# Rebalancing of the sample-load phase: K-tile evacuation moved to the Scalar engine, initial-slot gain moved to the Vector engine, token counting and next-context work reordered

A Trainium2 kernel in raw Bass, reviewed for correctness before it was run.

## The reference

~~~python
import numpy as np
import jax
import jax.numpy as jnp
def _softmax(x, axis=-1):
    return jax.nn.softmax(x, axis=axis)
def _gelu(x):
    return jax.nn.gelu(x, approximate=True)
def _silu(x):
    return jax.nn.silu(x)
def _sigmoid(x):
    return jax.nn.sigmoid(x)
def _layernorm(x, axis=-1, eps=1e-05):
    m = jnp.mean(x, axis=axis, keepdims=True)
    v = jnp.var(x, axis=axis, keepdims=True)
    return (x - m) / jnp.sqrt(v + eps)
def _scatter_add(tgt, idx, src, axis=0):
    return tgt.at[idx].add(src)
def _segment_sum(src, seg, n):
    return jax.ops.segment_sum(src, seg, n)
kernel_name = 'mk_pixart_resid_d1_seqx_r2_bda9a6'
def setup_inputs(seed: int=0):
    np.random.seed(seed)
    _w = jnp.asarray
    def _rec_inputs():
        import jax
        import jax.numpy as jnp
        _rk = jax.random.key(seed)
        x = -0.003379 + 0.9984 * jax.random.normal(jax.random.fold_in(_rk, 1), (4, 1024, 512), jnp.float32)
        _lenS = 1024 - jax.random.randint(jax.random.fold_in(_rk, 7), (4,), 0, max(1, 1024 // 4) + 1, jnp.int32)
        _lenS2 = 1024 - jax.random.randint(jax.random.fold_in(_rk, 8), (4,), 0, max(1, 1024 // 4) + 1, jnp.int32)
        cond_1024 = -0.0142567 + 1.00875 * jax.random.normal(jax.random.fold_in(_rk, 11), (4, 512), jnp.float32)
        _ctx_1024P = jax.random.normal(jax.random.fold_in(_rk, 12), (4, 16, 512), jnp.float32)
        _ctx_1024c = jax.random.dirichlet(jax.random.fold_in(_rk, 512), 0.3 * jnp.ones((16,), jnp.float32), (4, 1024))
        _ctx_1024t = jnp.einsum('bsk,bkd->bsd', _ctx_1024c, _ctx_1024P)
        _ctx_1024t = _ctx_1024t * jax.lax.rsqrt(jnp.mean(jnp.square(_ctx_1024t)) + 1e-12) * 0.953939
        ctx_1024 = -5.72187e-05 + 0.999849 * (_ctx_1024t + 0.3 * jax.random.normal(jax.random.fold_in(_rk, 612), (4, 1024, 512), jnp.float32))
        return (x, cond_1024, ctx_1024)
    x, cond_1024, ctx_1024 = _rec_inputs()
    def _L0_xcond_setup():
        import jax, jax.numpy as jnp
        import numpy as np
        B, N, K, D, T = (16, 2048, 16, 512, 3)
        EPS_ATTN = 1e-08
        LN_EPS = 1e-05
        def _ln(x, g, b):
            mu = jnp.mean(x, axis=-1, keepdims=True)
            var = jnp.mean(jnp.square(x - mu), axis=-1, keepdims=True)
            return (x - mu) * jax.lax.rsqrt(var + LN_EPS) * g + b
        key = jax.random.key(seed)
        ks = jax.random.split(key, 16)
        w = lambda k, i, o: jax.random.normal(k, (i, o), jnp.float32) * 0.02
        inp = {'x_cls': jax.random.normal(ks[0], (B, D), jnp.float32), 'x': jax.random.normal(ks[1], (B, N, D), jnp.float32), 'noise': jax.random.normal(ks[2], (B, K, D), jnp.float32), 'q_mu': jax.random.normal(ks[3], (1, 1, D), jnp.float32), 'q_logsig': jax.random.normal(ks[4], (1, 1, D), jnp.float32) * 0.02, 'lnkv_g': jnp.ones((D,), jnp.float32), 'lnkv_b': jnp.zeros((D,), jnp.float32), 'lnq_g': jnp.ones((D,), jnp.float32), 'lnq_b': jnp.zeros((D,), jnp.float32), 'lnm_g': jnp.ones((D,), jnp.float32), 'lnm_b': jnp.zeros((D,), jnp.float32), 'lnp_g': jnp.ones((D,), jnp.float32), 'lnp_b': jnp.zeros((D,), jnp.float32), 'wk': w(ks[5], D, D), 'bk': jnp.zeros((D,), jnp.float32), 'wv': w(ks[6], D, D), 'bv': jnp.zeros((D,), jnp.float32), 'wq': w(ks[7], D, D), 'bq': jnp.zeros((D,), jnp.float32), 'wu': w(ks[8], D, D), 'bu': jnp.zeros((D,), jnp.float32), 'w1': w(ks[9], D, D), 'b1': jnp.zeros((D,), jnp.float32), 'w2': w(ks[10], D, D), 'b2': jnp.zeros((D,), jnp.float32)}
        return inp
    _L0_xcond_all = _L0_xcond_setup()
    _L0_xcond_in = {k: v for k, v in _L0_xcond_all.items() if k in ('q_mu', 'q_logsig', 'lnkv_g', 'lnkv_b', 'lnq_g', 'lnq_b', 'lnm_g', 'lnm_b', 'lnp_g', 'lnp_b', 'wk', 'bk', 'wv', 'bv', 'wq', 'bq', 'wu', 'bu', 'w1', 'b1', 'w2', 'b2')}
    del _L0_xcond_all
    def _L0_ffn_setup():
        import math
        import jax, jax.numpy as jnp
        import numpy as np
        B, T, D = (4, 2048, 512)
        H = 16
        HD = D // H
        CAP = int(2048 * 0.125)
        DFF = int(D * 4 * 2 / 3)
        EPS = 1e-06
        def rmsnorm(x, g):
            return x * jax.lax.rsqrt(jnp.mean(x * x, axis=-1, keepdims=True) + EPS) * g
        key = jax.random.key(seed)
        ks = jax.random.split(key, 9)
        s = lambda k, shape: jax.random.normal(k, shape, jnp.float32) * 0.02
        return {'x': jax.random.normal(ks[0], (B, T, D), jnp.float32), 'w_router': s(ks[1], (D,)), 'W_qkv': s(ks[2], (3 * D, D)), 'W_out': s(ks[3], (D, D)), 'g1': jnp.ones((D,), jnp.float32), 'g2': jnp.ones((D,), jnp.float32), 'W1': s(ks[4], (DFF, D)), 'W2': s(ks[5], (DFF, D)), 'W3': s(ks[6], (D, DFF))}
    _L0_ffn_all = _L0_ffn_setup()
    _L0_ffn_in = {k: v for k, v in _L0_ffn_all.items() if k in ('w_router', 'W_qkv', 'W_out', 'g1', 'g2', 'W1', 'W2', 'W3')}
    del _L0_ffn_all
    return {'x': x, 'cond_1024': cond_1024, 'ctx_1024': ctx_1024, 'L0_xcond_q_mu': _L0_xcond_in['q_mu'], 'L0_xcond_q_logsig': _L0_xcond_in['q_logsig'], 'L0_xcond_lnkv_g': _L0_xcond_in['lnkv_g'], 'L0_xcond_lnkv_b': _L0_xcond_in['lnkv_b'], 'L0_xcond_lnq_g': _L0_xcond_in['lnq_g'], 'L0_xcond_lnq_b': _L0_xcond_in['lnq_b'], 'L0_xcond_lnm_g': _L0_xcond_in['lnm_g'], 'L0_xcond_lnm_b': _L0_xcond_in['lnm_b'], 'L0_xcond_lnp_g': _L0_xcond_in['lnp_g'], 'L0_xcond_lnp_b': _L0_xcond_in['lnp_b'], 'L0_xcond_wk': _L0_xcond_in['wk'], 'L0_xcond_bk': _L0_xcond_in['bk'], 'L0_xcond_wv': _L0_xcond_in['wv'], 'L0_xcond_bv': _L0_xcond_in['bv'], 'L0_xcond_wq': _L0_xcond_in['wq'], 'L0_xcond_bq': _L0_xcond_in['bq'], 'L0_xcond_wu': _L0_xcond_in['wu'], 'L0_xcond_bu': _L0_xcond_in['bu'], 'L0_xcond_w1': _L0_xcond_in['w1'], 'L0_xcond_b1': _L0_xcond_in['b1'], 'L0_xcond_w2': _L0_xcond_in['w2'], 'L0_xcond_b2': _L0_xcond_in['b2'], 'L0_ffn_w_router': _L0_ffn_in['w_router'], 'L0_ffn_W_qkv': _L0_ffn_in['W_qkv'], 'L0_ffn_W_out': _L0_ffn_in['W_out'], 'L0_ffn_g1': _L0_ffn_in['g1'], 'L0_ffn_g2': _L0_ffn_in['g2'], 'L0_ffn_W1': _L0_ffn_in['W1'], 'L0_ffn_W2': _L0_ffn_in['W2'], 'L0_ffn_W3': _L0_ffn_in['W3']}
def reference(x, cond_1024, ctx_1024, L0_xcond_q_mu, L0_xcond_q_logsig, L0_xcond_lnkv_g, L0_xcond_lnkv_b, L0_xcond_lnq_g, L0_xcond_lnq_b, L0_xcond_lnm_g, L0_xcond_lnm_b, L0_xcond_lnp_g, L0_xcond_lnp_b, L0_xcond_wk, L0_xcond_bk, L0_xcond_wv, L0_xcond_bv, L0_xcond_wq, L0_xcond_bq, L0_xcond_wu, L0_xcond_bu, L0_xcond_w1, L0_xcond_b1, L0_xcond_w2, L0_xcond_b2, L0_ffn_w_router, L0_ffn_W_qkv, L0_ffn_W_out, L0_ffn_g1, L0_ffn_g2, L0_ffn_W1, L0_ffn_W2, L0_ffn_W3):
    import jax
    import jax.numpy as jnp
    def _L0_xcond_ref(x_cls, x, noise, q_mu, q_logsig, lnkv_g, lnkv_b, lnq_g, lnq_b, lnm_g, lnm_b, lnp_g, lnp_b, wk, bk, wv, bv, wq, bq, wu, bu, w1, b1, w2, b2):
        import jax, jax.numpy as jnp
        import numpy as np
        B, N, K, D, T = (16, 2048, 16, 512, 3)
        EPS_ATTN = 1e-08
        LN_EPS = 1e-05
        def _ln(x, g, b):
            mu = jnp.mean(x, axis=-1, keepdims=True)
            var = jnp.mean(jnp.square(x - mu), axis=-1, keepdims=True)
            return (x - mu) * jax.lax.rsqrt(var + LN_EPS) * g + b
        scale = D ** (-0.5)
        x_in = _ln(x, lnkv_g, lnkv_b)
        k = x_in @ wk + bk
        v = x_in @ wv + bv
        slots = q_mu + jnp.exp(q_logsig) * noise
        for _ in range(T):
            prev = slots
            q = _ln(slots, lnq_g, lnq_b) @ wq + bq
            logits = jnp.einsum('bnd,bkd->bnk', k, q) / scale
            attn = jax.nn.softmax(logits, axis=-1) + EPS_ATTN
            attn = attn / jnp.sum(attn, axis=1, keepdims=True)
            upd = jnp.einsum('bnk,bnd->bkd', attn, v)
            slots = upd @ wu + bu + prev
            h = _ln(slots, lnm_g, lnm_b) @ w1 + b1
            slots = jax.nn.gelu(h, approximate=False) @ w2 + b2 + slots
            slots = _ln(slots + x_cls[:, None, :], lnp_g, lnp_b)
        return slots
    def _L0_ffn_ref(x, w_router, W_qkv, W_out, g1, g2, W1, W2, W3):
        import math
        import jax, jax.numpy as jnp
        import numpy as np
        B, T, D = (4, 2048, 512)
        H = 16
        HD = D // H
        CAP = int(2048 * 0.125)
        DFF = int(D * 4 * 2 / 3)
        EPS = 1e-06
        def rmsnorm(x, g):
            return x * jax.lax.rsqrt(jnp.mean(x * x, axis=-1, keepdims=True) + EPS) * g
        Bq, Tq, Dq = x.shape
        scores = x @ w_router
        _, idx = jax.lax.top_k(scores, CAP)
        x_sel = jnp.take_along_axis(x, idx[:, :, None], axis=1)
        h = rmsnorm(x_sel, g1)
        qkv = (h @ W_qkv.T).reshape(Bq, CAP, 3, H, HD)
        q, k, v = jnp.moveaxis(qkv, 2, 0)
        att = jnp.einsum('bqhd,bkhd->bhqk', q, k) / math.sqrt(HD)
        mask = jnp.triu(jnp.ones((CAP, CAP), bool), 1)
        att = jnp.where(mask, -jnp.inf, att)
        att = jax.nn.softmax(att, axis=-1)
        o = jnp.einsum('bhqk,bkhd->bqhd', att, v).reshape(Bq, CAP, Dq)
        x_attn = o @ W_out.T
        h2 = rmsnorm(x_sel + x_attn, g2)
        x_ff = jax.nn.silu(h2 @ W1.T) * (h2 @ W2.T) @ W3.T
        x_proc = x_sel + x_attn + x_ff
        out = x.at[jnp.arange(Bq)[:, None], idx].set(x_proc)
        return out
    x = x + _L0_xcond_ref(cond_1024, ctx_1024, _layernorm(x, axis=-1), L0_xcond_q_mu, L0_xcond_q_logsig, L0_xcond_lnkv_g, L0_xcond_lnkv_b, L0_xcond_lnq_g, L0_xcond_lnq_b, L0_xcond_lnm_g, L0_xcond_lnm_b, L0_xcond_lnp_g, L0_xcond_lnp_b, L0_xcond_wk, L0_xcond_bk, L0_xcond_wv, L0_xcond_bv, L0_xcond_wq, L0_xcond_bq, L0_xcond_wu, L0_xcond_bu, L0_xcond_w1, L0_xcond_b1, L0_xcond_w2, L0_xcond_b2)
    x = x + _L0_ffn_ref(_layernorm(x, axis=-1), L0_ffn_w_router, L0_ffn_W_qkv, L0_ffn_W_out, L0_ffn_g1, L0_ffn_g2, L0_ffn_W1, L0_ffn_W2, L0_ffn_W3)
    return x
_drawn_inputs = setup_inputs
def setup_inputs(seed=0):
    import zlib
    import numpy as np
    out = dict(_drawn_inputs(seed))
    spreads = {'L0_xcond_lnkv_g': (1.0, 0.2),
     'L0_xcond_lnkv_b': (0.0, 0.334),
     'L0_xcond_lnq_g': (1.0, 0.573),
     'L0_xcond_lnq_b': (0.0, 0.8),
     'L0_xcond_lnm_g': (1.0, 0.6),
     'L0_xcond_lnm_b': (0.0, 0.8),
     'L0_xcond_lnp_g': (1.0, 0.2),
     'L0_xcond_lnp_b': (0.0, 0.1),
     'L0_xcond_bk': (0.0, 0.271),
     'L0_xcond_bv': (0.0, 0.267),
     'L0_xcond_bq': (0.0, 0.8),
     'L0_xcond_bu': (0.0, 0.1),
     'L0_xcond_b1': (0.0, 0.431),
     'L0_xcond_b2': (0.0, 0.1),
     'L0_ffn_g1': (1.0, 0.6),
     'L0_ffn_g2': (1.0, 0.6)}
    factors = {'L0_xcond_q_logsig': 7.656, 'L0_ffn_W1': 3.47, 'L0_ffn_W2': 3.365, 'L0_ffn_W3': 3.37}
    for name, (base, spread) in spreads.items():
        noise = np.random.default_rng([zlib.crc32(name.encode()), seed]).standard_normal(out[name].shape)
        drawn = base * np.exp(spread * noise) if base else spread * noise
        out[name] = jnp.asarray(drawn.astype(out[name].dtype))
    for name, factor in factors.items():
        out[name] = (out[name] * factor).astype(out[name].dtype)
    return out
~~~

## The kernel before

This version passed the check below.

Parts that the change does not touch are left out, as marked.

~~~python
import concourse.bass as bass
from concourse import mybir
import numpy as np
B, S, D, P = 4, 1024, 512, 128
C = D // P
NT = S // P
ROUNDS = 3
EPS_ATTN = 1e-8
LN_EPS = 1e-5
RMS_EPS = 1e-6
LOGIT_SCALE = 1.0 / (D ** -0.5)
CAP = 256
QT = CAP // P
H, HD = 16, 32
DFF = 1365
FC = -(-DFF // P)
HALF = B * CAP // 2
HT = HALF // P
AHEAD = 4
RING = 4
SKIP = 1.0e6
NEG = -1.0e30
# ... lines 23 to 25 left out
ALU = mybir.AluOpType
ACT = mybir.ActivationFunctionType
AX = mybir.AxisListType
BASE = 16512
KB = 1024
def build(nc, a):
    sems = {}
    def sem(name):
        if name not in sems:
            sems[name] = nc.alloc_semaphore(name)
# ... lines 36 to 38 left out
    def scratch(name, shape, dt=f32):
        return nc.dram_tensor(name, shape, dt, kind="Internal").ap()
# ... lines 41 to 53 left out
    OP = 128 * KB
# ... lines 55 to 63 left out
    OR = OP + 56 * KB
# ... lines 65 to 73 left out
    OS = OR + 19 * KB
# ... lines 75 to 97 left out
    esum = small("esum", [P, NT])
    rinv = small("rinv", [P, NT])
    rcol = small("rcol", [P, NT])
    score = small("score", [P, NT])
    cnt = small("cnt", [P, NT, 3])
    rank = small("rank", [P, NT])
    over = small("over", [P, NT])
    idx = small("idx", [P, NT], i32)
    tokf = small("tokf", [P, NT])
    tokf2 = small("tokf2", [P, NT])
    toki = small("toki", [P, NT], i32)
    row_off = small("row_off", [P, 1])
    tok_off = small("tok_off", [P, 1])
    COLS = ["gkv", "bkv", "bk", "gq", "bql", "bq", "bv", "gm", "bm", "b1"]
    cols = {k: small(f"col_{k}", [P, C]) for k in COLS}
    kb, vb, uu, r1, b1p = (small(f"col_{k}", [P, C]) for k in ("kb", "vb", "uu", "r1", "b1p"))
    assert BASE + small_at[0] <= 229368, small_at[0]
    WST = ["wkT", "wqT", "wvT", "wu", "wq", "wk", "wv", "w1f", "w2f"]
    wst = {k: at(f"st_{k}", [P, C, D], 48 * KB + 8 * KB * i) for i, k in enumerate(WST)}
    foldf = at("foldf", [P, D], 120 * KB)
    prow = at("prow", [1, 8, D], OP + 32 * KB)
    pout = at("pout", [1, 3, D], OP + 48 * KB)
    c0out = small("c0out", [1, 1])
    wq = [at("wqkv_h", [P, C, 3 * D], 0, f32r), at("wqkv_l", [P, C, 3 * D], 96 * KB, f32r)]
    wo = [at("wo_h", [P, C, D], 24 * KB, f32r), at("wo_l", [P, C, D], 120 * KB, f32r)]
    vt = at("vt", [P, QT, D], 48 * KB)
    hn = at("hn", [P, QT, D], 92 * KB)
    wq_st = at("wqkv_st", [P, C, 3 * D], 32 * KB)
    wo_st = at("wo_st", [P, C, D], 56 * KB)
    prb = at("prb", [P, 3, 2, 3 * P], 52 * KB)
    yy = at("yy", [P, B * QT, D], 128 * KB)
# ... lines 129 to 155 left out
    ps = nc.alloc_psum_tensor("ps", [P, 8, 512], f32)
# ... lines 157 to 165 left out
    ALL = slice(None)
    def cut(j, n=P):
        return slice(j * n, (j + 1) * n)
    QS = 1.0 / (HD ** 0.5)
    SAMPLE = ROUNDS * NT
    SLOTS = SAMPLE + NT
    ZT = SAMPLE
    LAST = (ROUNDS - 1) * NT
    SPLITS = NT + 2
    def split_step(j, part=None):
        return j + 3 if part is None else 2 * part + j + 1
    HP = H // 2
    TL = (B - 1) * QT
    PLACE = [len(range(r, FC, RING)) for r in range(RING)]
# ... lines 180 to 205 left out
    def routed_pe(pe):
# ... lines 207 to 297 left out
        with pe.Fori(0, 2) as h:
            def up(ch):
# ... lines 300 to 307 left out
                last.then_inc(sem("up_done"), 1)
            def down(ch):
                pe.wait_ge(sem("gu_split"), h * FC + ch + 1)
                if ch == 0:
# ... lines 312 to 321 left out
    def routed_act(act, normalize, final_norm):
        A = nc.scalar
        def norm_gathered(tiles):
            for t in tiles:
                act.wait_ge(sem("nm_g"), 3 * t + 3)
# ... lines 327 to 431 left out
    def routed_dve(dve, stats, final_stats, scores, count_last):
        V = nc.vector
# ... lines 434 to 448 left out
        def masked_max(q, i):
# ... lines 450 to 454 left out
            V.scalar_tensor_tensor(m_, ps[:, b0:b0 + 2, 0:3 * P], QS,
                                   mask[:, :].rearrange("p (o k) -> p o k", o=1).to_broadcast([P, 2, 3 * P]),
                                   ALU.mult, ALU.add).then_inc(sem("masked_ready"), 1)
            dve.wait_ge(sem("masked_ready"), q * HP + i + 1)
            for t, cs in enumerate((slice(0, P), slice(P, 3 * P))):
# ... lines 460 to 540 left out
        with dve.Fori(0, 2) as h:
# ... lines 542 to 553 left out
            for ch in range(FC):
                r = ch % 2
                dve.wait_ge(sem("sil_ready"), h * FC + ch + 1)
                V.tensor_tensor(gu[:, r, :], sil[:, r, :], bank(5 + 2 * r), ALU.mult).then_inc(sem("gu_ready"), 1)
                dve.wait_ge(sem("gu_hi"), h * FC + ch + 1)
                V.tensor_tensor(guT[1][:, r, :], gu[:, r, :], guT[0][:, r, :].bitcast(f32), ALU.subtract)\
# ... lines 560 to 567 left out
    def routed_pool(pool, rstd, final_tiles, scatter):
        G = nc.gpsimd
        def gather(out, tiles, done, samples=B):
            for t in tiles:
                G.indirect_dma_start(out=out[:, t, :], out_offset=None, in_=x1_d[0:samples * S, :],
# ... lines 573 to 642 left out
    with block:
        @block.sync
        def _(sp):
            def load_rows():
                sp.dma_start(aux[:, 0, :], rows_d[0].partition_broadcast(P)).then_inc(sem("rows_in"), 16)
                sp.dma_start(rows[:, 2, :], rows_d[1].partition_broadcast(P)).then_inc(sem("rows_in"), 16)
                sp.dma_start(rows[:, 0, :], rows_d[2].partition_broadcast(P)).then_inc(sem("rows_in"), 16)
                sp.dma_start(rows[:, 1, :], a["qmu"].partition_broadcast(P)).then_inc(sem("rows_in"), 16)
                sp.dma_start(rows[:, 3, :], a["wr"].partition_broadcast(P)).then_inc(sem("rows_in"), 16)
            def load_folds(which):
                for i in which:
# ... lines 654 to 691 left out
            def turn_scores(b, more):
# ... lines 693 to 698 left out
                if more:
                    sp.wait_ge(sem("kv_done"), (b + 1) * 16 + 8)
                    sp.nop(nofuse=True)
                    sp.dma_start(score_row[:, :], score_d[b].partition_broadcast(P)).then_inc(sem("score_in"), 16)
                else:
                    sp.dma_start(aux[:, 2:4, :], score_d[b].rearrange("(r d) -> r d", r=2).partition_broadcast(P))\
                        .then_inc(sem("score_in"), 16)
            for i, k in enumerate(COLS):
                sp.dma_start(cols[k][:, :], a[k]).then_inc(sem("cols_in"), 16)
            for i, k in enumerate(("gkv_row", "bu", "b2", "qls")):
                sp.dma_start(prow[0:1, i, :], a[k].rearrange("(o d) -> o d", o=1)).then_inc(sem("prow_in"), 16)
# ... lines 710 to 722 left out
            sp.wait_ge(sem("rows_ready"), 1 + B)
            sp.wait_ge(sem("pcol_read"), 8)
            sp.dma_start(rows_d.rearrange("(o r) d -> o r d", o=1), pout[0:1, 0:3, :]).then_inc(sem("rows_out"), 16)
            sp.dma_start(cb_d.rearrange("(o b) d -> o b d", o=1), prow[0:1, 4:8, :]).then_inc(sem("rows_out"), 16)
# ... lines 727 to 751 left out
        def _(pe):
# ... lines 753 to 769 left out
            pe.wait_ge(sem("wst_c"), 4 * 16)
            col_product("wk", cols["bkv"], bank(0)[:, 0:4]).then_inc(sem("pcol"), 1)
            col_product("wv", cols["bkv"], bank(1)[:, 0:4]).then_inc(sem("pcol"), 1)
            col_product("wq", cols["bql"], bank(2)[:, 0:4]).then_inc(sem("pcol"), 1)
            col_product("w1f", cols["bm"], bank(3)[:, 0:4]).then_inc(sem("pcol"), 1)
            pe.wait_ge(sem("pcol_read"), 4)
            for w, col, bk_ in (("wkT", uu, 1), ("wu", vb, 2)):
                for e in range(C):
# ... lines 778 to 783 left out
            last.then_inc(sem("pcol"), 1)
            col_product("wqT", kb, bank(0)[:, 0:4]).then_inc(sem("pcol"), 1)
            pe.wait_ge(sem("pool_step"), 4)
            pe.wait_ge(sem("consts"), 3)
            def transposes(src, dst_bank):
                for c in range(C):
                    last = nc.tensor.transpose(bank(dst_bank)[:, cut(c)], src[:, cut(c)], ident[:, :])
                return last
            def load_sample(b, first):
                for i in range(0 if first else 2, NT):
                    ctx_transpose(b, i)
                u = 0
                if first:
                    pe.wait_ge(sem("fold_ready"), 8)
                    pe.wait_ge(sem("pcol_read"), 8)
                else:
                    pe.wait_ge(sem("folds_in0"), b * 2 * 16)
                    pe.wait_ge(sem("down_read"), AHEAD + b * SAMPLE)
                for nh in range(2):
                    pe.wait_ge(sem("lo_c"), b * NT + 4 * nh + 4)
                    for t in range(C):
                        if u >= 6:
                            pe.wait_ge(sem("kv_read"), b * 16 + u - 5)
                        for c in range(C):
                            last = mm3(pe, bank(u % 6), pair(m1, ALL, c, cut(t)),
                                       pair(zT, ALL, c, cut(nh, 512)), c == 0, c == C - 1)
                        last.then_inc(sem("kv_done"), 1)
                        u += 1
                if not first:
                    pe.wait_ge(sem("folds_in1"), b * 2 * 16)
                for i in range(NT):
                    pe.wait_ge(sem("kv_read"), b * 16 + u - 5)
                    for c in range(C):
                        last = mm3(pe, bank(u % 6), pair(zT, ALL, c, cut(i)), pair(m2, ALL, c, ALL),
                                   c == 0, c == C - 1)
                    last.then_inc(sem("kv_done"), 1)
                    u += 1
                    if i >= 5:
# ... lines 822 to 833 left out
            def slot_round(g, yc, last=False, ctx_of=None):
# ... lines 835 to 864 left out
                def update(j, part=None):
                    pe.wait_ge(sem("prob_split"), SPLITS * g + split_step(j, part))
                    if j < 6:
                        pe.wait_ge(sem("exp_done"), n8 + (6 if j < 2 else NT))
                    else:
                        pe.wait_ge(sem("upd_read"), n8 + j - 5)
# ... lines 871 to 884 left out
                CB = ((2, 3, 4, 5), (0, 1, 2, 3))
# ... lines 886 to 895 left out
                DB = (2, 3, 4, 5, 4, 5, 0, 1)
                def down(j):
                    h = j // 4
                    if j in (4, 5):
# ... lines 900 to 913 left out
                m_transpose(5); update(7); m_transpose(6)
                down(0); down(1); m_transpose(7); down(2); down(3)
                hidden(1, 0); hidden(1, 1)
                if not last:
                    z_transpose(yn, 0)
                hidden(1, 2)
                if not last:
                    z_transpose(yn, 1)
                hidden(1, 3)
                down(4)
                if not last:
                    z_transpose(yn, 2)
                down(5)
                if not last:
                    z_transpose(yn, 3)
                if ctx_of is not None:
                    ctx_transpose(ctx_of, 0)
                down(6)
                if ctx_of is not None:
                    ctx_transpose(ctx_of, 1)
                down(7)
            def rounds(b, ctx_of=None):
                with pe.Fori(0, ROUNDS - 1) as t:
                    slot_round(b * ROUNDS + t, b * ZT + t * NT)
                slot_round(b * ROUNDS + ROUNDS - 1, b * ZT + LAST, True, ctx_of)
            load_sample(0, True)
            with pe.Fori(0, B - 1) as b:
                rounds(b, b + 1)
                load_sample(b + 1, False)
            rounds(B - 1)
            routed_pe(pe)
        @block.scalar
        def _(act):
            act.wait_ge(sem("prow_in"), 16 * 5)
            nc.scalar.activation(pout[0:1, 2, :], prow[0:1, 3, :], ACT.Exp).then_inc(sem("rows_ready"), 1)
            act.wait_ge(sem("wst_d"), 16)
# ... lines 950 to 954 left out
            def load_sample(b, first):
                n8 = b * NT
                for i in range(NT):
                    act.wait_ge(sem("nm_c"), 3 * (n8 + i) + 3)
                    if i >= 2:
                        act.wait_ge(sem("tr_c"), n8 + i - 1)
                        act.wait_ge(sem("craw_ready"), n8 + i - 1)
                    elif not first:
                        act.wait_ge(sem("tr_m"), b * SAMPLE)
                    normalize("c", zbuf[:, i % 2, :], ctx[:, i, :], i).then_inc(sem("zo_c"), 1)
                    if i == 1 and first:
                        act.wait_ge(sem("w_split"), 2)
                    if i >= 1:
                        hi_transposed("c", n8, i - 1)
                hi_transposed("c", n8, NT - 1)
                if first:
                    act.wait_ge(sem("rows_in"), 5 * 16)
                def kv_hi(u):
                    act.wait_ge(sem("kv_read"), b * 16 + u + 1)
                    g = gbuf[:, u % 2, :]
                    dst = kT[0][:, u % 4, cut(u // 4, 512)] if u < 8 else v[0][:, u - 8, :]
                    nc.scalar.activation(dst, g, ACT.Copy).then_inc(sem("kv_hi"), 1)
                for u in range(NT):
                    kv_hi(u)
                    if not first and u >= 2:
                        final_norm(b - 1, u - 2)
                if not first:
                    final_norm(b - 1, 6)
                    final_norm(b - 1, 7)
                yc = b * ZT
                for j in range(NT):
                    if not first and j % 4 == 0:
                        act.wait_ge(sem(f"x1_out{j // 4}"), b * 16)
                    kv_hi(8 + j)
                    act.wait_ge(sem("nm_x"), 3 * (n8 + j) + 3)
                    if not first:
                        act.wait_ge(sem("base_ready"), (b - 1) * NT + j + 1)
                        act.wait_ge(sem("score_ready"), (b - 1) * NT + j + 1)
                    normalize("x", slots[:, j, :], tbuf[:, j % 2, :], j).then_inc(sem("x_normed"), 1)
                    if j + 2 < NT:
                        act.wait_ge(sem("x_normed"), n8 + j + 1)
                        act.nop(nofuse=True)
                        act.dma_start(tbuf[:, j % 2, :], a["x"][b, cut(j + 2), :]).then_inc(sem(f"xs_in{j % 2}"), 16)
# ... lines 998 to 1003 left out
            def z_normalize(yc, j):
                act.wait_ge(sem("nm_z"), 3 * (yc + j) + 3)
                if j >= 2:
                    act.wait_ge(sem("tr_z"), yc + j - 1)
                normalize("z", zbuf[:, j % 2, :], slots[:, j, :], j).then_inc(sem("zo_z"), 1)
            def hi_transposed(k, n, j):
                act.wait_ge(sem(f"tr_{k}"), n + j + 1)
                nc.scalar.activation(zT[0][:, :, cut(j)], bank(6 + j % 2).rearrange("p (c n) -> p c n", c=C), ACT.Copy)\
                    .then_inc(sem(f"hi_{k}"), 1)
            def prob_split_hi(act, g, j, part=None):
                n8 = g * NT
                act.wait_ge(sem("prob_ready"), n8 + (4 if part == 0 else NT))
                if j >= 2:
                    act.wait_ge(sem("upd_done"), n8 + j - 1)
# ... lines 1018 to 1020 left out
            def slot_round(g, yc, last=False):
                n8 = g * NT
                for i in range(NT):
                    act.wait_ge(sem("nb_ready"), n8 + i + 1)
                    b0 = 2 * ((i + 1) % 3)
                    nc.scalar.activation(prob[:, :, i, :], ps[:, b0:b0 + 2, :], ACT.Exp, bias=nb[:, i:i + 1],
                                         scale=LOGIT_SCALE, accum_out=esum[:, i:i + 1]).then_inc(sem("exp_done"), 1)
                    if i == 5:
                        prob_split_hi(act, g, 0, 0); prob_split_hi(act, g, 1, 0)
                def m_normalize(j):
                    act.wait_ge(sem("nm_m"), 3 * (n8 + j) + 3)
                    if j >= 2:
                        act.wait_ge(sem("tr_m"), n8 + j - 1)
                    normalize("m", zbuf[:, j % 2, :], slots[:, j, :], j).then_inc(sem("zo_m"), 1)
                CB = ((2, 3, 4, 5), (0, 1, 2, 3))
                def gelu(h, f):
# ... lines 1037 to 1075 left out
            def final_norm(b, j):
                act.wait_ge(sem("nm_f"), 3 * (b * NT + j) + 3)
                normalize("f", slots[:, j, :], stg[:, j, :], j).then_inc(sem("xn_ready"), 1)
            def rounds(b):
                with act.Fori(0, ROUNDS - 1) as t:
# ... lines 1081 to 1093 left out
        def _(dve):
            V = nc.vector
# ... lines 1096 to 1122 left out
                        dve.wait_ge(sem("ctx_in0"), 16)
                        stats("c", 0, u - 5, ctx[:, u - 5, :])
            dve.wait_ge(sem("pcol"), 4)
            for i, (dst, b) in enumerate(((kb, "bk"), (vb, "bv"), (uu, "bq"), (b1p, "b1"))):
                V.tensor_tensor(dst[:, :], bank(i)[:, 0:4], cols[b][:, :], ALU.add).then_inc(sem("pcol_read"), 1)
            dve.wait_ge(sem("prow_in"), 16 * 5)
            for b in range(B):
                V.tensor_tensor(prow[0:1, 4 + b, :], prow[0:1, 4 + b, :], prow[0:1, 2, :], ALU.add)\
                    .then_inc(sem("rows_ready"), 1)
            dve.wait_ge(sem("pcol"), 8)
            V.tensor_tensor(pout[0:1, 0, :], ps[0:1, 1, :], prow[0:1, 0, :], ALU.mult).then_inc(sem("pcol_read"), 1)
            V.tensor_tensor(pout[0:1, 1, :], ps[0:1, 2, :], prow[0:1, 1, :], ALU.add).then_inc(sem("pcol_read"), 1)
            V.tensor_copy(c0out[0:1, 0:1], ps[0:1, 3, 0:1]).then_inc(sem("pcol_read"), 1)
            V.tensor_copy(r1[:, :], bank(0)[:, 0:4]).then_inc(sem("pcol_read"), 1)
            dve.wait_ge(sem("pcol_read"), 8)
            dve.wait_ge(sem("w_hi"), 2)
            V.tensor_tensor(w2[1][:, :, :], wst["w2f"][:, :, :], w2[0][:, :, :].bitcast(f32), ALU.subtract)\
                .then_inc(sem("w_split"), 1)
            V.tensor_tensor(w1[1][:, :, :], wst["w1f"][:, :, :], w1[0][:, :, :].bitcast(f32), ALU.subtract)\
                .then_inc(sem("w_split"), 1)
            dve.wait_ge(sem("w_split"), 2)
            dve.wait_ge(sem("pool_step"), 5)
            dve.wait_ge(sem("gpbp_in"), 2 * 16)
            def lo_transposed(k, n, j):
                dve.wait_ge(sem(f"hi_{k}"), n + j + 1)
                V.tensor_tensor(zT[1][:, :, cut(j)], bank(6 + j % 2).rearrange("p (c n) -> p c n", c=C),
                                zT[0][:, :, cut(j)].bitcast(f32), ALU.subtract).then_inc(sem(f"lo_{k}"), 1)
            def z_stats(sc, yc, j):
                dve.wait_ge(sem("slots_ready"), sc + j + 1)
                stats("z", yc, j, slots[:, j, :])
            def dot_m(b, i):
# ... lines 1154 to 1156 left out
                V.tensor_tensor_reduce(out=aux[:, 1, :], in0=zbuf[:, i % 2, :], in1=aux[:, 0, :], scale=1.0,
                                       scalar=0.0, op0=ALU.mult, op1=ALU.add, accum_out=craw[:, i:i + 1])\
                    .then_inc(sem("craw_ready"), 1)
            def ctx_stats(b, i):
                dve.wait_ge(sem(f"ctx_in{i // 4}"), (b + 1) * 16)
                stats("c", b * NT, i, ctx[:, i, :])
            def load_sample(b, first):
                n8 = b * NT
                if first:
                    dve.wait_ge(sem("rows_in"), 5 * 16)
                    dve.wait_ge(sem("c0_in"), 16)
                for i in range(0 if first else 2, NT):
                    dot_m(b, i)
                    lo_transposed("c", n8, i)
                    if i + 3 < NT:
                        ctx_stats(b, i + 3)
                dve.wait_ge(sem("craw_ready"), n8 + NT)
                V.tensor_scalar(cr[:, :], craw[:, :], c0[:, 0:1], LOGIT_SCALE, ALU.add, ALU.mult)
                def kv_lo(u):
                    dve.wait_ge(sem("kv_hi"), b * 16 + u + 1)
                    hi, lo = ((t[:, u % 4, cut(u // 4, 512)] for t in kT) if u < 8 else
                              (t[:, u - 8, :] for t in v))
                    V.tensor_tensor(lo, gbuf[:, u % 2, :], hi.bitcast(f32), ALU.subtract).then_inc(sem("kv_lo"), 1)
                def kv_in(u):
                    dve.wait_ge(sem("kv_done"), b * 16 + u + 1)
                    if u >= 2:
                        dve.wait_ge(sem("kv_lo"), b * 16 + u - 1)
                    if u < 8:
                        t = u % 4
                        ins = V.tensor_scalar(gbuf[:, u % 2, :], bank(u % 6), r1[:, t:t + 1],
                                              cols["gq"][:, t:t + 1], ALU.add, ALU.mult)
                    else:
                        ins = V.tensor_tensor(gbuf[:, u % 2, :], bank(u % 6), rows[:, 2, :], ALU.add)
                    ins.then_inc(sem("kv_read"), 1)
                for u in range(NT):
                    kv_in(u)
                    if u >= 1:
                        kv_lo(u - 1)
                    if not first:
                        final_stats(b - 1, u)
                        if u >= 3:
                            scores(b - 1, u - 3, zbuf[:, 0, :])
                kv_in(8)
                kv_lo(7)
                if not first:
                    for j in range(5, NT):
                        scores(b - 1, j, zbuf[:, 0, :])
                sc, yc = b * SLOTS, b * ZT
                for j in range(NT):
                    u = 8 + j
                    if j >= 1:
                        kv_in(u)
                        if not first and j == 5:
                            for k in range(2):
                                dve.wait_ge(sem(f"base_out{k}"), b * (NT // 2 * 16))
                        kv_lo(u - 1)
                    dve.wait_ge(sem(f"xs_in{j % 2}"), (b * 4 + j // 2 + 1) * 16)
                    stats("x", n8, j, tbuf[:, j % 2, :])
                    if j >= 3:
                        z_stats(sc, yc, j - 3)
                    if not first and 3 <= j < 7:
                        if j == 3:
                            dve.wait_ge(sem("score_in"), b * 16)
                        for k in (2 * j - 6, 2 * j - 5):
                            count_tokens(b - 1, k, score_row[:, :], unread[:, :], unread_eq[:, :])
                kv_lo(15)
                lo_transposed("z", yc, 0)
                z_stats(sc, yc, 5); lo_transposed("z", yc, 1)
                z_stats(sc, yc, 6); lo_transposed("z", yc, 2)
                z_stats(sc, yc, 7); lo_transposed("z", yc, 3)
                if not first:
                    rank_tokens(b - 1)
            def count_tokens(b, j, row, junk, junk_eq):
                s_j = score[:, j:j + 1]
                n = b * 3 * NT + 3 * j
                if j:
                    dve.wait_ge(sem("counted"), n)
                    V.tensor_scalar(junk[:, 0:j * P], row[:, 0:j * P], s_j, None, ALU.is_ge, ALU.add,
                                    accum_out=cnt[:, j, 0:1]).then_inc(sem("counted"), 1)
                else:
                    V.memset(cnt[:, 0, 0:1], 0.0).then_inc(sem("counted"), 1)
                V.tensor_scalar(junk[:, j * P:S], row[:, j * P:S], s_j, None, ALU.is_gt, ALU.add,
                                accum_out=cnt[:, j, 1:2]).then_inc(sem("counted"), 1)
                V.scalar_tensor_tensor(junk_eq, row[:, cut(j)], s_j, tri[:, :], ALU.is_equal, ALU.mult,
                                       accum_out=cnt[:, j, 2:3]).then_inc(sem("counted"), 1)
            def rank_tokens(b):
# ... lines 1243 to 1255 left out
            def final_stats(b, j):
                n8 = b * NT
                dve.wait_ge(sem(f"xf_in{j // 4}"), (b + 1) * 16)
                V.tensor_tensor(stg[:, j, :], stg[:, j, :], slots[:, j, :], ALU.add).then_inc(sem("x1_ready"), 1)
                dve.wait_ge(sem("x1_ready"), n8 + j + 1)
                stats("f", n8, j, stg[:, j, :])
# ... lines 1262 to 1268 left out
            def slot_round(g, sc, yc, last=False, ctx_of=None):
# ... lines 1270 to 1288 left out
                for i in range(NT):
# ... lines 1290 to 1293 left out
                    V.scalar_tensor_tensor(tm[:, i:i + 1], mx[:, i:i + 1], LOGIT_SCALE, cr[:, i:i + 1],
                                           ALU.mult, ALU.add).then_inc(sem("mx_ready"), 1)
                    dve.wait_ge(sem("mx_ready"), 2 * (n8 + i) + 2)
                    V.tensor_tensor(nb[:, i:i + 1], cr[:, i:i + 1], tm[:, i:i + 1], ALU.subtract)\
# ... lines 1298 to 1303 left out
                def add_update(j):
                    dve.wait_ge(sem("upd_done"), n8 + j + 1)
                    V.scalar_tensor_tensor(slots[:, j, :], bank(j % 6), rcol[:, j:j + 1], slots[:, j, :],
                                           ALU.mult, ALU.add).then_inc(sem("upd_read"), 1)
                    dve.wait_ge(sem("upd_read"), n8 + j + 1)
                    stats("m", n8, j, slots[:, j, :])
                DB = (2, 3, 4, 5, 4, 5, 0, 1)
                def residual(j):
                    dve.wait_ge(sem("cb_added"), n8 + j + 1)
                    if j >= 2:
                        dve.wait_ge(sem("slots_ready"), sn + j - 1)
                    dve.wait_ge(sem("down_done"), n8 + j + 1)
                    V.tensor_tensor(tbuf[:, j % 2, :], bank(DB[j]), slots[:, j, :], ALU.add).then_inc(sem("down_read"), 1)
                    dve.wait_ge(sem("down_read"), AHEAD + n8 + j + 1)
                    stats("p", n8, j, tbuf[:, j % 2, :])
                def gained(j):
                    t = tbuf[:, j % 2, :]
                    dve.wait_ge(sem("mv_p"), 2 * (n8 + j) + 2)
                    V.scalar_tensor_tensor(t, t, mv["p"][:, j, 0:1], gp_row[:, :], ALU.subtract, ALU.mult)\
                        .then_inc(sem("gp_step"), 1)
                def new_slots(j):
                    dve.wait_ge(sem("gp_step"), n8 + j + 1)
                    dve.wait_ge(sem("nm_p"), 3 * (n8 + j) + 2)
                    V.scalar_tensor_tensor(slots[:, j, :], tbuf[:, j % 2, :], rs["p"][:, j, 0:1], bp_row[:, :],
                                           ALU.mult, ALU.add).then_inc(sem("slots_ready"), 1)
                    if not last:
                        z_stats(sn, yn, j)
# ... lines 1331 to 1354 left out
                    lo_transposed("z", yn, 1)
                residual(4); gained(4)
                if not last:
                    lo_transposed("z", yn, 2)
                residual(5); new_slots(4); gained(5)
                if not last:
                    lo_transposed("z", yn, 3)
                    residual(6); new_slots(5); gained(6)
                    residual(7); new_slots(6); gained(7)
                    new_slots(7)
                elif ctx_of is None:
                    residual(6); new_slots(5); gained(6)
                    residual(7); new_slots(6); gained(7)
                    new_slots(7)
                else:
                    ctx_stats(ctx_of, 0)
                    residual(6); new_slots(5); gained(6)
                    ctx_stats(ctx_of, 1)
                    dve.wait_ge(sem("rows_in"), (ctx_of + 1) * 5 * 16)
                    residual(7); new_slots(6); gained(7)
                    dot_m(ctx_of, 0); lo_transposed("c", ctx_of * NT, 0)
                    ctx_stats(ctx_of, 2)
                    new_slots(7)
                    ctx_stats(ctx_of, 3)
                    dot_m(ctx_of, 1); lo_transposed("c", ctx_of * NT, 1)
                    ctx_stats(ctx_of, 4)
                if last:
                    dve.wait_ge(sem("slots_ready"), sn + NT)
            def z_tail(yc):
                for j in range(4, NT):
                    lo_transposed("z", yc, j)
            def rounds(b, ctx_of=None):
                with dve.Fori(0, ROUNDS - 1) as t:
                    yc = b * ZT + t * NT
                    z_tail(yc)
                    slot_round(b * ROUNDS + t, b * SLOTS + t * NT, yc)
                z_tail(b * ZT + LAST)
                slot_round(b * ROUNDS + ROUNDS - 1, b * SLOTS + LAST, b * ZT + LAST, True, ctx_of)
            def count_last(i):
                if i < 2:
                    return
                if i == 2:
                    dve.wait_ge(sem("score_in"), B * 16)
                for j in ((i - 2,) if i < HP - 1 else (i - 2, i - 1, i)):
                    count_tokens(B - 1, j, aux[:, 2:4, :].rearrange("p r d -> p (r d)"),
# ... lines 1400 to 1409 left out
        def _(pool):
            G = nc.gpsimd
# ... lines 1412 to 1424 left out
            for c in range(C):
                G.tensor_scalar(wst["w1f"][:, c, :], wst["w1f"][:, c, :], cols["gm"][:, c:c + 1], None, ALU.mult)\
                    .then_inc(sem("w1_scaled"), 1)
            def rstd(k, n, j):
                pool.wait_ge(sem(f"mv_{k}"), 2 * (n + j) + 2)
                pool.nop(nofuse=True)
# ... lines 1431 to 1435 left out
                G.tensor_scalar(rs[k][:, j, 1:2], mv[k][:, j, 0:1], rs[k][:, j, 0:1], -1.0, ALU.mult, ALU.mult)\
                    .then_inc(sem(f"nm_{k}"), 1)
            def load_sample(b, first):
                n8 = b * NT
                yc = b * ZT
# ... lines 1441 to 1444 left out
                pool.wait_ge(sem("rows_in"), (b + 1) * 5 * 16)
                pool.nop(nofuse=True)
                for j in range(NT):
                    rstd("x", n8, j)
                    if j >= 1:
                        initial_slots(n8, j - 1)
                    if j >= 3:
                        rstd("z", yc, j - 3)
                initial_slots(n8, NT - 1)
                for j in range(5, NT):
                    rstd("z", yc, j)
                if not first:
                    scatter(b - 1)
                    pool.wait_ge(sem("scattered"), b * NT * 16)
            def initial_slots(n8, j):
                pool.wait_ge(sem("x_normed"), n8 + j + 1)
                G.tensor_tensor(slots[:, j, :], slots[:, j, :], rows[:, 0, :], ALU.mult).then_inc(sem("si_step"), 1)
                pool.wait_ge(sem("si_step"), n8 + j + 1)
                G.tensor_tensor(slots[:, j, :], slots[:, j, :], rows[:, 1, :], ALU.add).then_inc(sem("slots_ready"), 1)
            def scatter(b):
                pool.wait_ge(sem("idx_ready"), b * 3 + 2)
                pool.nop(nofuse=True)
                for j in range(NT):
                    G.indirect_dma_start(out=tok_d, in_=toki[:, j:j + 1], in_offset=None,
                                         out_offset=bass.IndirectOffsetOnAxis(ap=idx[:, j:j + 1], axis=0),
                                         bounds_check=B * CAP - 1, oob_is_err=False).then_inc(sem("scattered"), 16)
            def slot_round(g, yc, last=False, ctx_of=None):
                n8 = g * NT
                acc = colacc[:, :].rearrange("p (h n) -> p h n", h=2)
                for i in range(NT):
                    pool.wait_ge(sem("prob_ready"), n8 + i + 1)
                    pool.nop(nofuse=True)
                    if i == 0:
                        ins = G.tensor_copy(acc, prob[:, :, 0, :])
                    else:
# ... lines 1480 to 1482 left out
                        else:
                            G.tensor_tensor(acc[:, 0, :], acc[:, 0, :], prob[:, 0, i, :], ALU.add)\
                                .then_inc(sem("colacc_half"), 1)
                            ins = G.tensor_tensor(acc[:, 1, :], acc[:, 1, :], prob[:, 1, i, :], ALU.add)
                    ins.then_inc(sem("colacc_ready"), 1)
                def add_cb(j):
                    pool.wait_ge(sem("zo_m"), n8 + j + 1)
                    G.tensor_tensor(slots[:, j, :], slots[:, j, :], cb_row[:, :], ALU.add).then_inc(sem("cb_added"), 1)
                yn = yc + NT
                def split_gelu(h, f):
# ... lines 1493 to 1502 left out
                add_cb(6); add_cb(7)
                def rstd_z(j):
                    if not last:
                        rstd("z", yn, j)
                def rstd_c(*tiles):
                    if ctx_of is not None:
                        for i in tiles:
                            rstd("c", ctx_of * NT, i)
                rstd("p", n8, 0); rstd("p", n8, 1)
                rstd_z(0); rstd("p", n8, 2)
                split_gelu(1, 0)
                rstd_z(1); rstd("p", n8, 3)
                split_gelu(1, 1)
                rstd_z(2)
                split_gelu(1, 2); split_gelu(1, 3)
                rstd_z(3)
                rstd("p", n8, 4); rstd("p", n8, 5)
                rstd_z(4); rstd_c(0); rstd("p", n8, 6)
                rstd_z(5); rstd_c(1); rstd("p", n8, 7)
                rstd_z(6); rstd_z(7)
                rstd_c(2, 3, 4)
            def final_tiles(b):
                n8 = b * NT
                for j in range(NT):
                    rstd("f", n8, j)
                    if j >= 2:
                        base(b, j - 2)
                base(b, NT - 2); base(b, NT - 1)
            def base(b, j):
                pool.wait_ge(sem("xn_ready"), b * NT + j + 1)
                if j >= 2:
                    pool.wait_ge(sem(f"base_out{j % 2}"), (b * 4 + j // 2) * 16)
                G.tensor_tensor(aux[:, 4 + j % 2, :], stg[:, j, :], slots[:, j, :], ALU.add)\
                    .then_inc(sem("base_ready"), 1)
            def rounds(b, ctx_of=None):
                pool.wait_ge(sem("cb_in"), (b + 1) * 16)
                pool.nop(nofuse=True)
# ... lines 1540 to 1548 left out
_NAMES = {
# ... lines 1550 to 1557 left out
_TURNED = {
# ... lines 1559 to 1561 left out
def kernel(**inputs):
# ... lines 1563 to 1580 left out
    for k, t in laid.items():
        t = _np.ascontiguousarray(t)
        arrays[f"in_{k}_dram"] = t
        args[k] = nc.dram_tensor(f"in_{k}_dram", t.shape, _mybir.dt.from_np(t.dtype), kind="ExternalInput").ap()
    args["out"] = nc.dram_tensor("out_0_dram", (B, S, D), f32, kind="ExternalOutput").ap()
# ... lines 1586 to 1589 left out
~~~

## The change

The change takes load off the Vector and GpSimd engines while a sample is loaded. ScalarE now evacuates the eight K tiles from PSUM in one affine step, `gq*x + gq*r1`, using a precomputed `gr1` column; VectorE keeps the eight V tiles and takes over the gain multiply of the initial slots from GpSimd. Token counting moves behind the first z transposes. In the last round of a sample, the next sample's context work moves behind the final down projections, so the current slots finish sooner.

~~~diff
--- before.py
+++ after.py
@@ -109,9 +109,9 @@
     row_off = small("row_off", [P, 1])
     tok_off = small("tok_off", [P, 1])
     COLS = ["gkv", "bkv", "bk", "gq", "bql", "bq", "bv", "gm", "bm", "b1"]
     cols = {k: small(f"col_{k}", [P, C]) for k in COLS}
-    kb, vb, uu, r1, b1p = (small(f"col_{k}", [P, C]) for k in ("kb", "vb", "uu", "r1", "b1p"))
+    kb, vb, uu, r1, b1p, gr1 = (small(f"col_{k}", [P, C]) for k in ("kb", "vb", "uu", "r1", "b1p", "gr1"))
     assert BASE + small_at[0] <= 229368, small_at[0]
     WST = ["wkT", "wqT", "wvT", "wu", "wq", "wk", "wv", "w1f", "w2f"]
     wst = {k: at(f"st_{k}", [P, C, D], 48 * KB + 8 * KB * i) for i, k in enumerate(WST)}
     foldf = at("foldf", [P, D], 120 * KB)
@@ -925,14 +925,12 @@
                     z_transpose(yn, 2)
                 down(5)
                 if not last:
                     z_transpose(yn, 3)
+                down(6); down(7)
                 if ctx_of is not None:
                     ctx_transpose(ctx_of, 0)
-                down(6)
-                if ctx_of is not None:
                     ctx_transpose(ctx_of, 1)
-                down(7)
             def rounds(b, ctx_of=None):
                 with pe.Fori(0, ROUNDS - 1) as t:
                     slot_round(b * ROUNDS + t, b * ZT + t * NT)
                 slot_round(b * ROUNDS + ROUNDS - 1, b * ZT + LAST, True, ctx_of)
@@ -969,10 +967,16 @@
                 hi_transposed("c", n8, NT - 1)
                 if first:
                     act.wait_ge(sem("rows_in"), 5 * 16)
                 def kv_hi(u):
+                    g = gbuf[:, u % 2, :]
+                    if u < 8:
+                        act.wait_ge(sem("kv_done"), b * 16 + u + 1)
+                        if u >= 2:
+                            act.wait_ge(sem("kv_lo"), b * 16 + u - 1)
+                        nc.scalar.activation(g, bank(u % 6), ACT.Identity, bias=gr1[:, u % 4:u % 4 + 1],
+                                             scale=cols["gq"][:, u % 4:u % 4 + 1]).then_inc(sem("kv_read"), 1)
                     act.wait_ge(sem("kv_read"), b * 16 + u + 1)
-                    g = gbuf[:, u % 2, :]
                     dst = kT[0][:, u % 4, cut(u // 4, 512)] if u < 8 else v[0][:, u - 8, :]
                     nc.scalar.activation(dst, g, ACT.Copy).then_inc(sem("kv_hi"), 1)
                 for u in range(NT):
                     kv_hi(u)
@@ -1134,8 +1138,9 @@
             V.tensor_tensor(pout[0:1, 1, :], ps[0:1, 2, :], prow[0:1, 1, :], ALU.add).then_inc(sem("pcol_read"), 1)
             V.tensor_copy(c0out[0:1, 0:1], ps[0:1, 3, 0:1]).then_inc(sem("pcol_read"), 1)
             V.tensor_copy(r1[:, :], bank(0)[:, 0:4]).then_inc(sem("pcol_read"), 1)
             dve.wait_ge(sem("pcol_read"), 8)
+            V.tensor_tensor(gr1[:, :], r1[:, :], cols["gq"][:, :], ALU.mult).then_inc(sem("pcol_read"), 1)
             dve.wait_ge(sem("w_hi"), 2)
             V.tensor_tensor(w2[1][:, :, :], wst["w2f"][:, :, :], w2[0][:, :, :].bitcast(f32), ALU.subtract)\
                 .then_inc(sem("w_split"), 1)
             V.tensor_tensor(w1[1][:, :, :], wst["w1f"][:, :, :], w1[0][:, :, :].bitcast(f32), ALU.subtract)\
@@ -1176,55 +1181,58 @@
                     dve.wait_ge(sem("kv_hi"), b * 16 + u + 1)
                     hi, lo = ((t[:, u % 4, cut(u // 4, 512)] for t in kT) if u < 8 else
                               (t[:, u - 8, :] for t in v))
                     V.tensor_tensor(lo, gbuf[:, u % 2, :], hi.bitcast(f32), ALU.subtract).then_inc(sem("kv_lo"), 1)
-                def kv_in(u):
+                def v_in(u):
                     dve.wait_ge(sem("kv_done"), b * 16 + u + 1)
-                    if u >= 2:
-                        dve.wait_ge(sem("kv_lo"), b * 16 + u - 1)
-                    if u < 8:
-                        t = u % 4
-                        ins = V.tensor_scalar(gbuf[:, u % 2, :], bank(u % 6), r1[:, t:t + 1],
-                                              cols["gq"][:, t:t + 1], ALU.add, ALU.mult)
-                    else:
-                        ins = V.tensor_tensor(gbuf[:, u % 2, :], bank(u % 6), rows[:, 2, :], ALU.add)
-                    ins.then_inc(sem("kv_read"), 1)
+                    dve.wait_ge(sem("kv_lo"), b * 16 + u - 1)
+                    V.tensor_tensor(gbuf[:, u % 2, :], bank(u % 6), rows[:, 2, :], ALU.add)\
+                        .then_inc(sem("kv_read"), 1)
+                def gained_input(j):
+                    dve.wait_ge(sem("x_normed"), n8 + j + 1)
+                    V.tensor_tensor(slots[:, j, :], slots[:, j, :], rows[:, 0, :], ALU.mult).then_inc(sem("si_step"), 1)
+                def count(*tiles):
+                    if not first:
+                        for k in tiles:
+                            count_tokens(b - 1, k, score_row[:, :], unread[:, :], unread_eq[:, :])
                 for u in range(NT):
-                    kv_in(u)
                     if u >= 1:
                         kv_lo(u - 1)
                     if not first:
                         final_stats(b - 1, u)
                         if u >= 3:
                             scores(b - 1, u - 3, zbuf[:, 0, :])
-                kv_in(8)
+                v_in(8)
                 kv_lo(7)
                 if not first:
                     for j in range(5, NT):
                         scores(b - 1, j, zbuf[:, 0, :])
                 sc, yc = b * SLOTS, b * ZT
                 for j in range(NT):
                     u = 8 + j
                     if j >= 1:
-                        kv_in(u)
+                        v_in(u)
                         if not first and j == 5:
                             for k in range(2):
                                 dve.wait_ge(sem(f"base_out{k}"), b * (NT // 2 * 16))
                         kv_lo(u - 1)
                     dve.wait_ge(sem(f"xs_in{j % 2}"), (b * 4 + j // 2 + 1) * 16)
                     stats("x", n8, j, tbuf[:, j % 2, :])
+                    if j >= 1:
+                        gained_input(j - 1)
                     if j >= 3:
                         z_stats(sc, yc, j - 3)
-                    if not first and 3 <= j < 7:
-                        if j == 3:
-                            dve.wait_ge(sem("score_in"), b * 16)
-                        for k in (2 * j - 6, 2 * j - 5):
-                            count_tokens(b - 1, k, score_row[:, :], unread[:, :], unread_eq[:, :])
                 kv_lo(15)
+                gained_input(7)
                 lo_transposed("z", yc, 0)
                 z_stats(sc, yc, 5); lo_transposed("z", yc, 1)
+                if not first:
+                    dve.wait_ge(sem("score_in"), b * 16)
+                count(0)
                 z_stats(sc, yc, 6); lo_transposed("z", yc, 2)
+                count(1)
                 z_stats(sc, yc, 7); lo_transposed("z", yc, 3)
+                count(2, 3, 4, 5, 6, 7)
                 if not first:
                     rank_tokens(b - 1)
             def count_tokens(b, j, row, junk, junk_eq):
                 s_j = score[:, j:j + 1]
@@ -1366,16 +1374,16 @@
                     residual(6); new_slots(5); gained(6)
                     residual(7); new_slots(6); gained(7)
                     new_slots(7)
                 else:
+                    residual(6); new_slots(5); gained(6)
                     ctx_stats(ctx_of, 0)
-                    residual(6); new_slots(5); gained(6)
+                    residual(7); new_slots(6); gained(7)
                     ctx_stats(ctx_of, 1)
+                    new_slots(7)
                     dve.wait_ge(sem("rows_in"), (ctx_of + 1) * 5 * 16)
-                    residual(7); new_slots(6); gained(7)
+                    ctx_stats(ctx_of, 2)
                     dot_m(ctx_of, 0); lo_transposed("c", ctx_of * NT, 0)
-                    ctx_stats(ctx_of, 2)
-                    new_slots(7)
                     ctx_stats(ctx_of, 3)
                     dot_m(ctx_of, 1); lo_transposed("c", ctx_of * NT, 1)
                     ctx_stats(ctx_of, 4)
                 if last:
@@ -1456,10 +1464,8 @@
                 if not first:
                     scatter(b - 1)
                     pool.wait_ge(sem("scattered"), b * NT * 16)
             def initial_slots(n8, j):
-                pool.wait_ge(sem("x_normed"), n8 + j + 1)
-                G.tensor_tensor(slots[:, j, :], slots[:, j, :], rows[:, 0, :], ALU.mult).then_inc(sem("si_step"), 1)
                 pool.wait_ge(sem("si_step"), n8 + j + 1)
                 G.tensor_tensor(slots[:, j, :], slots[:, j, :], rows[:, 1, :], ALU.add).then_inc(sem("slots_ready"), 1)
             def scatter(b):
                 pool.wait_ge(sem("idx_ready"), b * 3 + 2)
@@ -1516,11 +1522,11 @@
                 rstd_z(2)
                 split_gelu(1, 2); split_gelu(1, 3)
                 rstd_z(3)
                 rstd("p", n8, 4); rstd("p", n8, 5)
-                rstd_z(4); rstd_c(0); rstd("p", n8, 6)
-                rstd_z(5); rstd_c(1); rstd("p", n8, 7)
-                rstd_z(6); rstd_z(7)
+                rstd_z(4); rstd("p", n8, 6)
+                rstd_z(5); rstd_c(0); rstd("p", n8, 7)
+                rstd_z(6); rstd_c(1); rstd_z(7)
                 rstd_c(2, 3, 4)
             def final_tiles(b):
                 n8 = b * NT
                 for j in range(NT):
~~~

## The check

The check is the build for the chip, then a run in the instruction-level simulator with its race detector on. The run must end, and the outputs must be finite and agree with the reference within bounds. The ways it can end:

A. it passes
B. a data race: two accesses to the same memory (SBUF, PSUM or DRAM) that nothing orders, a PSUM bank conflict among them
C. a semaphore race: a wait that different increments can meet, or an increment or clear that is not ordered with a wait and can change what the wait sees
D. deadlock or hang: instructions wait on each other for ever, whether the build finds the cycle, the simulator stops, or the run times out
E. NaN or inf turns up in an output or on the way
F. wrong values: finite, but they differ from the reference by more than the check allows
G. a read of memory that was never written or still holds another tile's data, or an access out of bounds
H. the build refuses the kernel: no space, an operand or instruction that the hardware rules do not allow, or a check of the builder such as low-precision accumulation
I. the chip stops the program with an error

## The review, before the run

**`kv_read`, the place that deserves the least trust.** VectorE used to make all 16 increments per sample. Now ScalarE makes those for u = 0..7 (the `ACT.Identity` in `kv_hi`) and VectorE those for u = 8..15 (`v_in`). Waits go by count, so the ScalarE increments must all precede the first VectorE one.

- `v_in(8)` waits for `kv_done >= b*16 + 9` and `kv_lo >= b*16 + 7`.
- The second wait covers `kv_lo(0..6)`. Through `kv_hi >= b*16 + 7` it covers ScalarE up to the copy of tile 6, so 7 increments of `kv_read`.
- The Identity of tile 7 comes after that copy on ScalarE, and it waits only for `kv_done >= b*16 + 8` and `kv_lo >= b*16 + 6`.
- `kv_lo(7)`, the first VectorE instruction that depends on tile 7, is issued after `v_in(8)`: `v_in(8)` then `kv_lo(7)`.
- The PE does not close the gap. Its group u = 8 needs only `kv_read >= b*16 + 3`.

So increment 8 can come from ScalarE's Identity(7) or from VectorE's `v_in(8)`. Two waits use that value:

- ScalarE's own `act.wait_ge(sem("kv_read"), b * 16 + u + 1)` at u = 7. If VectorE meets it, the Copy may read `gbuf[:, 1, :]` before Identity(7) has written it.
- The PE's `kv_read >= b*16 + u - 5` at u = 13. If VectorE meets it, the PE may overwrite bank 1 while ScalarE still reads tile 7 from it.

The neighbours are sound. Value 7 has only ScalarE increments behind it. Value 9 needs both, since `v_in(9)` waits for `kv_lo(7)`. In later samples `final_norm` and `scores` add work but no edge from Identity(7) to `v_in(8)`.

By likely timing ScalarE finishes first, so values would come out right. A detector that reasons about ordering should still object. `rows_ready` also has two incrementing engines, but its visible wait asks for the full total, 1 + B.

**`gr1`.** VectorE waits for `pcol_read >= 8` before reading `r1`. Nobody waits for increment 9. ScalarE passes `w_split >= 2` in the first sample, and both of those increments come from later VectorE instructions, so `gr1` is ordered. `gq*(x+r1) = gq*x + gq*r1`, and [P,1] scale and bias are legal for an activation.

**`gbuf`.** Identity(u) waits for `kv_lo(u-2)`, which itself waited for the copy. `v_in(8)` reuses half 0 after `kv_lo(6)`. For u = 0 and 1 of a later sample, `kv_done` carries the PE's `lo_c` wait, so earlier VectorE work is finished.

**Initial slots.** The order is ScalarE normalize, `x_normed`, VectorE multiply, `si_step`, Pool add, `slots_ready`. This chain makes eight increments of each per sample. VectorE already waited on `rows_in` in both the first and later samples. `z_stats(j-3)` needs the multiply from iteration j-2, so there is no cycle.

**Context reordering.** Pool takes p6, c0, p7, c1, c2..4. VectorE produces stats p6, c0, p7, c1, then c2 before `lo_transposed` of c0, and c3 before that of c1. ScalarE needs normalize c1 before hi c0 and normalize c2 before hi c1; both are fed in time. The PE's `down(7)` no longer waits behind context transposes. No deadlock found.

**Counting.** `count(0..7)` keeps its order, so the `counted` arithmetic is unchanged, and `score_in` is waited before it. The buffers stay live longer. The sync engine's reload waits are among the omitted lines, which leaves a small risk.

**Space.** `gr1` adds one [P, 4] column against the `229368` assertion. The remaining room cannot be computed from what is shown.

Chances: A 0.14, B 0.12, C 0.65, D 0.03, E 0.01, F 0.02, G 0.01, H 0.02, I 0.00.

Forecast: C

## The result

The version failed with a semaphore race.

~~~text
SemaphoreRace: DVE (I-8425) increments semaphore 152:kv_read from 8 to 9 and is not ordered after Activation (I-6197)'s wait for it >= 8, which can be met by Activation (I-6195) (incremented it to 8) and also by this update: on hardware the wait may pass after either.
~~~

## The repair

A later version passed the same check. Against the failing version:

~~~diff
--- before.py
+++ after.py
@@ -1195,20 +1195,20 @@
                         for k in tiles:
                             count_tokens(b - 1, k, score_row[:, :], unread[:, :], unread_eq[:, :])
                 for u in range(NT):
                     if u >= 1:
                         kv_lo(u - 1)
                     if not first:
                         final_stats(b - 1, u)
                         if u >= 3:
                             scores(b - 1, u - 3, zbuf[:, 0, :])
+                kv_lo(7)
                 v_in(8)
-                kv_lo(7)
                 if not first:
                     for j in range(5, NT):
                         scores(b - 1, j, zbuf[:, 0, :])
                 sc, yc = b * SLOTS, b * ZT
                 for j in range(NT):
                     u = 8 + j
                     if j >= 1:
                         v_in(u)
                         if not first and j == 5:
~~~

## Why

**The fault.** The change gives `kv_read` two incrementing engines. ScalarE makes increments 1 to 8 of a sample with the `ACT.Identity` evacuations, `.then_inc(sem("kv_read"), 1)` under `if u < 8`. VectorE makes increments 9 to 16 in `v_in`. Every wait goes by count alone, so a wait for 8 means "K tile 7 is evacuated" only if VectorE cannot increment before that point. Nothing in the failing version guarantees this.

**Working it out for the first sample (b = 0).**

- `v_in(8)` waits for `kv_done >= 9` and, through `dve.wait_ge(sem("kv_lo"), b * 16 + u - 1)`, for `kv_lo >= 7`.
- The seventh `kv_lo` increment is `kv_lo(6)`, which waited for `kv_hi >= 7`. That shows ScalarE has finished the copy of tile 6, so seven `kv_read` increments exist.
- After that copy, ScalarE runs the Identity of tile 7, which waits for `kv_done >= 8` and `kv_lo >= 6`. It then waits for `kv_read >= 8` (`b * 16 + u + 1` with u = 7) and copies.
- VectorE's first wait that depends on tile 7 is in `kv_lo(7)`, for `kv_hi >= 8`. The failing code issues it after `v_in(8)`: `v_in(8)` then `kv_lo(7)`.

After the tile 6 copy there is therefore no path from Identity(7), or from ScalarE's wait for 8, to the increment in `v_in(8)`. Either increment can be the eighth.

**Matching the message.** It names a DVE increment of `kv_read` "from 8 to 9". After eight ScalarE increments, the first VectorE one is `v_in(8)` of the first sample. The Activation wait for `>= 8` is the one before the copy of tile 7, and the Activation increment to 8 is Identity(7). In the simulated run ScalarE came first. The checker objects because the other order is allowed.

**A second wait in the same position.** The PE's `pe.wait_ge(sem("kv_read"), b * 16 + u - 5)` asks for 8 at u = 13. It guards bank 13 % 6 = 1, the same bank as tile 7 (7 % 6 = 1). The tool stopped at the ScalarE wait and says nothing about this one.

**The repair.** It swaps two lines, so `kv_lo(7)` comes before `v_in(8)`. On VectorE, `kv_lo(7)` waits for `kv_hi >= b*16 + 8`. That increment comes from the copy of tile 7, which sits behind ScalarE's wait for `kv_read >= 8`, which sits behind Identity(7).

So `v_in(8)` now increments only after that wait has passed, and increment 8 is always ScalarE's. The same edge fixes the meaning of the PE's wait for 8. Later samples run the same lines, so they are covered too.

This is a cure, since it adds the missing order between the engines. It closes no cycle: `kv_lo(7)` depends on Identity(7) and its copy, whose waits on other engines in `kv_hi(7)` are for `kv_done >= b*16 + 8` and `kv_lo >= b*16 + 6`, and the repaired version passed the check, so its run ended. The price is that `v_in(8)` no longer overlaps the copy of tile 7.

**What has nothing to do with it.** The `gr1` column, the move of the gain multiply to VectorE, the later token counting and the reordered context work are unchanged between the failing and the passing version.

**Not settled.** The runs do not show whether the checker would also have reported the PE's wait, or whether any run would have given wrong values. Giving the K tiles and V tiles separate semaphores would also remove the ambiguity (not run).

## On a chip

Harm is possible on a chip. If `v_in(8)` finished before Identity(7), ScalarE's copy could read a half of `gbuf` not yet fully rewritten, and the PE could write bank 1 while ScalarE still reads it, which the Trainium skill's PSUM page says raises a collision error and spoils data. That such an order is allowed rests on the code; in the run shown ScalarE came first, and how often the other order would occur is not shown.

## The review in hindsight

The review was right in letter and in cause. The deciding step was to count what `v_in(8)` really waits for: `kv_lo >= b*16 + 7` reaches only the copy of tile 6, and "`kv_lo(7)`, the first VectorE instruction that depends on tile 7, is issued after `v_in(8)`". From that it named the exact increment and the exact ScalarE wait that the tool reports.

It also checked the neighbouring values 7 and 9 and found them sound, which leaves the hand-over as the one open place; the two-line repair agrees. Its remark that ScalarE would likely finish first fits the message, where Activation "incremented it to 8". No real flaw stands out.

## What to carry to other kernels

When part of a loop moves to another engine but keeps incrementing the same semaphore, go to the hand-over and ask whether the new engine's first increment is ordered after the old engine's last increment. Follow the new engine's waits back tile by tile: a double-buffer wait on tile u-2 does not cover tile u-1. Where the new engine already has an instruction that depends on the last tile, issuing it before the first new increment can supply the missing order, as the two swapped lines did here.
